# A change to a kernel

A Trainium2 kernel in raw Bass. Each change is traced through the code before it is run; then its result is given, and at the end why.

## The inputs

From the reference program:

~~~python
kernel_name = 'mk_xattn_ffn_d1_seqx_r2_847cc9'
~~~

The reference program's inputs, by name, type and shape:

~~~text
x: float32 [8, 512, 512]
ctx_1024: float32 [8, 512, 512]
mask_BxSxS2_bk1: bool [8, 512, 512]
L0_xattn_W_merge: float32 [512, 512]
L0_xattn_b_merge: float32 [512]
L0_ffn_clip_x: float32 [1]
L0_ffn_clip_down: float32 [1]
L0_ffn_w_gate: float32 [1408, 512]
L0_ffn_w_up: float32 [1408, 512]
L0_ffn_w_down: float32 [512, 1408]
~~~

## The kernel

This version passes the check below. Parts that the changes do not touch are left out, as marked.

~~~python
from contextlib import ExitStack
import concourse.bass as bass
from concourse import mybir
F32 = mybir.dt.float32
F32R = mybir.dt.float32r
F16 = mybir.dt.float16
BF16 = mybir.dt.bfloat16
U8 = mybir.dt.uint8
I8 = mybir.dt.int8
ALU = mybir.AluOpType
ACT = mybir.ActivationFunctionType
AX_X = mybir.AxisListType.X
ALL_MAX = bass.bass_isa.ReduceOp.max
P = 128
LOWEST = -3.0e38
MASKED = -2.0 ** 100
ROUND = 12582912.0
QMAX = 127.0
EPS = 1e-5
def cross_attention_ffn(nc, x, context, mask, w_merge, b_merge, clip_x, clip_down,
                        w_gate, w_up, w_down, out):
    B, L, D = x.shape
    I = w_gate.shape[0]
    T = L // P
    NI = I // P
    SCALE = float(D) ** -0.5
    DA = (NI + 1) // 2
# ... lines 28 to 32 left out
    x1_dram = nc.dram_tensor("x1_dram", (B, P, T * D), F32, kind="Internal").ap()
    h_dram = nc.dram_tensor("h_dram", (B, P, NI * L), F32, kind="Internal").ap()
    d_scale_dram = nc.dram_tensor("d_scale_dram", (T, P), F32, kind="Internal").ap()
    with ExitStack() as whole:
        def keep(name, shape, dt):
            return whole.enter_context(nc.sbuf_tensor(name, shape, dt))
# ... lines 39 to 51 left out
        x_back = whole.enter_context(nc.semaphore("x_back"))
        x_free = [whole.enter_context(nc.semaphore(f"x_free{i}")) for i in range(3)]
        def attention():
            with ExitStack() as ctx:
                def sb(name, shape, dt):
                    return ctx.enter_context(nc.sbuf_tensor(name, shape, dt))
                def pb(name, shape, dt):
                    return ctx.enter_context(nc.psum_tensor(name, shape, dt))
                def sem(name):
                    return ctx.enter_context(nc.semaphore(name))
# ... lines 62 to 74 left out
                WCOLS = max(4 * D, 2 * D + I)
# ... lines 76 to 127 left out
                def loads_of_x(n):
                    return 16 * (n // 3 + (n % 3 != 0))
                def c_loaded(n):
                    return 16 * (n // 2 + n % 2)
                def gu_tiles(n):
                    first = 3 * (n // 2) + 2 * (n % 2)
                    return range(first, min(first + 2 - n % 2, NI)) if n < B - 1 else range(0)
                def down_tile(n):
                    return n // 2 if n % 2 else None
                def gu_columns(n, g, i):
                    tiles = gu_tiles(n)
                    at = (g * len(tiles) + i - tiles[0]) * D
                    return slice(at, at + D)
                def down_columns(n):
                    at = 2 * len(gu_tiles(n)) * D
                    return slice(at, at + I)
                def w_columns(n):
                    return 2 * len(gu_tiles(n)) * D + (I if n % 2 else 0)
                def w_banks(n):
                    gu = [(g, i) for g in range(2) for i in gu_tiles(n)]
                    half = [("d", 0, DA), ("d", DA, NI)] if n % 2 else []
                    if not gu:
                        return [None, None, *half]
                    return [("gu", g, i) for g, i in gu] + half
                def through(n, count):
                    return sum(count(m) for m in range(n + 1))
                def banks_used(n):
                    return sum(b is not None for b in w_banks(n))
                def w_count(n, k):
                    return through(n - 1, banks_used) + sum(b is not None for b in w_banks(n)[:k + 1])
                def parts(n):
                    return (len(gu_tiles(n)) > 0) + n % 2
                def rounds(n):
                    return 2 * len(gu_tiles(n)) + n % 2
                def w_loads(n):
                    return 16 * (2 * (len(gu_tiles(n)) > 0) + n % 2)
# ... lines 164 to 166 left out
                def _(sp):
                    def load_c(n):
                        sp.dma_start(cx[n % 2][:], ctx_t[n]).then_inc(c_in[n % 2], 16)
                    def load_x(n):
                        sp.dma_start(xs[n % 3][:], x_t[n]).then_inc(x_in[n % 3], 16)
                    def load_mask(n):
                        sp.dma_start(mk[:], mask_t[n]).then_inc(mask_in, 16)
                    def load_w(n):
                        tiles = gu_tiles(n)
                        if len(tiles):
                            for g, w in enumerate((w_gate, w_up)):
                                at = gu_columns(n, g, tiles[0]).start
                                sp.dma_start(
                                    wst[:, at:at + len(tiles) * D].rearrange("p (t d) -> p t d", d=D),
                                    w[tiles[0] * P:(tiles[-1] + 1) * P, :].rearrange("(t p) d -> p t d", p=P)).then_inc(w_in, 16)
                        if n % 2:
                            r = down_tile(n)
                            sp.dma_start(wst[:, down_columns(n)], w_down[r * P:(r + 1) * P, :]).then_inc(w_in, 16)
                    def store_x1(n, t):
                        sp.wait_ge(x1_made, T * n + t + 1)
                        sp.dma_start(x1_dram[n].rearrange("p (t d) -> p t d", t=T)[:, t, :],
                                     xs[n % 3][:, t, :]).then_inc(x_free[n % 3], 16)
                    def store_scale(n):
                        r = down_tile(n)
                        sp.wait_ge(w_step, through(n, parts))
                        with nc.allow_non_contiguous_dma(reason="scales of a few rows"):
                            sp.dma_start(d_scale_dram[r].rearrange("(p a) -> p a", a=1),
                                         d_step[:, r:r + 1]).then_inc(scale_stored, 16)
# ... lines 195 to 238 left out
                def _(gp):
                    def make_mneg(n):
                        gp.wait_ge(mask_in, 16 * (n + 1))
                        if n:
                            gp.wait_ge(masked, T * n)
                        nc.gpsimd.tensor_scalar(mneg[:], mk[:], MASKED, None, ALU.mult).then_inc(mneg_made, 1)
                    def make_rstd1(n):
                        if n == 0:
                            for t in range(T):
                                gp.wait_ge(var1, t + 1)
                                nc.gpsimd.tensor_tensor(rstd1[:, t:t + 1], ve1[:, t:t + 1], minus_half[:, t:t + 1],
                                                        ALU.pow).then_inc(rstd1_made, 1)
                        else:
                            gp.wait_ge(var1, T + n)
                            nc.gpsimd.tensor_tensor(rstd1[:], ve1[:], minus_half[:], ALU.pow).then_inc(rstd1_made, 1)
                    def make_rstd2(m):
                        gp.wait_ge(var2, m + 1)
                        nc.gpsimd.tensor_tensor(ln2[:, m, 4 * T:5 * T], ve2[:, m, :], minus_half[:],
                                                ALU.pow).then_inc(rstd2_made, 1)
                    def add_bias(n):
                        if n == 0:
                            gp.wait_ge(const_in, 48)
                        for t in range(T):
                            gp.wait_ge(q_ready, T * n + t + 1)
                            nc.gpsimd.tensor_tensor(xs[n % 3][:, t, :], xs[n % 3][:, t, :], bias[:],
                                                    ALU.add).then_inc(resid_ready, 1)
                    def make_c_lo(n):
                        gp.wait_ge(c_hid, n + 1)
                        nc.gpsimd.tensor_tensor(c_lo[:], cx[n % 2][:], c_hi[:].bitcast(F32), ALU.subtract).then_inc(c_ready, 1)
                    nc.gpsimd.memset(minus_half[:], -0.5).then_inc(consts, 1)
                    nc.gpsimd.memset(ident[:], 0.0).then_inc(consts, 1)
                    gp.wait_ge(consts, 2)
                    nc.gpsimd.affine_select(out=ident[:], in_=ident[:], compare_op=ALU.not_equal, fill=1.0,
                                            base=0, pattern=[[-1, P]], channel_multiplier=1).then_inc(consts, 1)
                    gp.wait_ge(consts, 3)
                    nc.gpsimd.tensor_copy(ident16[:], ident[:]).then_inc(consts, 1)
                    make_rstd1(0)
                    make_mneg(0)
                    for n in range(B):
                        add_bias(n)
                        if n < B - 1:
                            make_rstd1(n + 1)
                            make_mneg(n + 1)
                        make_c_lo(n)
                        if n:
                            make_rstd2(n - 1)
                    make_rstd2(B - 1)
                @block.scalar
                def _(act):
                    def transposed_hi(n, g):
                        act.wait_ge(t_done, 2 * T * n + g + 1)
                        if n and g in (0, T):
                            act.wait_ge(s_done, T * n)
                        dst = cT_hi if g < T else qT_hi
                        r = slice(g % T * P, (g % T + 1) * P)
                        nc.scalar.activation(dst[:, :, r], tr[g % 4][:].rearrange("p (h l) -> p h l", h=T),
                                             ACT.Copy).then_inc(t_hi, 1)
                    def exps(n, t):
                        act.wait_ge(nmaxed, T * n + t + 1)
                        nc.scalar.activation(probs[t % 3][:], probs[t % 3][:], ACT.Exp, bias=nmax[:, t:t + 1],
                                             scale=SCALE, accum_out=rsum[:, t:t + 1]).then_inc(exped, 1)
                    def probs_hi(n, t):
                        act.wait_ge(rinved, T * n + t + 1)
                        if n and t == 0:
                            act.wait_ge(g_done, T * n)
                        nc.scalar.activation(p_hi[:, t, :], probs[t % 3][:], ACT.Copy,
                                             scale=rinv[:, t:t + 1]).then_inc(p_hid, 1)
                    def mixed_hi(n, k):
                        act.wait_ge(g_done, T * n + k + 1)
                        if n and k == 0:
                            act.wait_ge(o_done, T * n)
                        nc.scalar.activation(g_hi[:, k, :], mm[k][:], ACT.Copy).then_inc(g_hid, 1)
                    def merge_hi(k):
                        act.wait_ge(wm_done, k + 1)
                        nc.scalar.activation(wm_hi[:, k, :], tr[k][:], ACT.Copy).then_inc(wm_hid, 1)
                    def norm1(n, t):
                        act.wait_ge(nmr1_made, n + T if n else t + 1)
                        if n and t == 0:
                            act.wait_ge(t_done, 2 * T * n)
                        nc.scalar.activation(qn[:, t, :], xs[n % 3][:, t, :], ACT.Identity, bias=nmr1[:, t:t + 1],
                                             scale=rstd1[:, t:t + 1]).then_inc(q_ready, 1)
                    def context_hi(n):
                        if n:
                            act.wait_ge(c_in[n % 2], c_loaded(n))
                            act.wait_ge(o_done, T * n)
                        else:
                            for t in range(T):
                                act.wait_ge(c0_in[t], 16)
                        nc.scalar.activation(c_hi[:], cx[n % 2][:], ACT.Copy).then_inc(c_hid, 1)
                    def weights_round(n):
                        act.wait_ge(w_inved, through(n, parts))
# ... lines 330 to 340 left out
                    def weights_out(n, k):
# ... lines 342 to 347 left out
                        if kind == "gu":
                            nc.scalar.activation(gu_T[:, a, :, b * P:(b + 1) * P],
                                                 held[:, 0:D].rearrange("p (h r) -> p h r", h=T),
                                                 ACT.Copy).then_inc(w_out, 1)
                        else:
                            r = down_tile(n)
                            nc.scalar.activation(wd_T[:, a:b, r * P:(r + 1) * P],
                                                 held[:, 0:(b - a) * P].rearrange("p (i r) -> p i r", r=P),
                                                 ACT.Copy).then_inc(w_out, 1)
                    act.wait_ge(consts, 4)
                    nc.scalar.activation(expc[:, 0:1], minus_half[:, 0:1], ACT.Exp).then_inc(warmed, 1)
# ... lines 359 to 408 left out
                def _(dve):
                    def transposed_lo(n, g):
                        dve.wait_ge(t_hi, 2 * T * n + g + 1)
                        hi, lo = (cT_hi, cT_lo) if g < T else (qT_hi, qT_lo)
                        r = slice(g % T * P, (g % T + 1) * P)
                        nc.vector.tensor_tensor(lo[:, :, r], tr[g % 4][:].rearrange("p (h l) -> p h l", h=T),
                                                hi[:, :, r].bitcast(F32), ALU.subtract).then_inc(t_lo, 1)
                    def merge_lo(k):
                        dve.wait_ge(wm_hid, k + 1)
                        nc.vector.tensor_tensor(wm_lo[:, k, :], tr[k][:], wm_hi[:, k, :].bitcast(F32),
                                                ALU.subtract).then_inc(wm_ready, 1)
                    def first_norm(t):
                        dve.wait_ge(x0_in[t], 16)
                        nc.vector.bn_stats(st1[:, t, :], xs[0][:, t, :]).then_inc(stat1, 1)
                        dve.wait_ge(stat1, t + 1)
                        nc.vector.bn_aggr(mv1[:, t, :], st1[:, t, :]).then_inc(mean1, 1)
                        dve.wait_ge(mean1, t + 1)
                        nc.vector.tensor_scalar_add(ve1[:, t:t + 1], mv1[:, t, 1:2], EPS).then_inc(var1, 1)
                    def first_bias(t):
                        dve.wait_ge(rstd1_made, t + 1)
                        nc.vector.scalar_tensor_tensor(nmr1[:, t:t + 1], mv1[:, t, 0:1], -1.0, rstd1[:, t:t + 1], ALU.mult,
                                                       ALU.mult).then_inc(nmr1_made, 1)
                    def row_stats1(n, a, b):
                        if a == 0:
                            dve.wait_ge(x_in[n % 3], loads_of_x(n))
                        for t in range(a, b):
                            nc.vector.bn_stats(st1[:, t, :], xs[n % 3][:, t, :]).then_inc(stat1, 1)
                        if b < T:
                            return
                        dve.wait_ge(stat1, T * (n + 1))
                        for t in range(T):
                            nc.vector.bn_aggr(mv1[:, t, :], st1[:, t, :]).then_inc(mean1, 1)
                        dve.wait_ge(mean1, T * (n + 1))
                        nc.vector.tensor_scalar_add(ve1[:], mv1[:, :, 1], EPS).then_inc(var1, 1)
                    def row_bias1(n):
                        dve.wait_ge(rstd1_made, n + T)
                        dve.wait_ge(q_ready, T * n)
                        nc.vector.scalar_tensor_tensor(nmr1[:], mv1[:, :, 0], -1.0, rstd1[:], ALU.mult,
                                                       ALU.mult).then_inc(nmr1_made, 1)
                    def mask_and_max(n, t):
                        dve.wait_ge(s_done, T * n + t + 1)
                        if t == 0:
                            dve.wait_ge(mneg_made, n + 1)
                        if t >= 3:
                            dve.wait_ge(p_ready, T * n + t - 2)
                        nc.vector.tensor_tensor_reduce(
                            out=probs[t % 3][:], in0=mm[t][:], in1=mneg[:, t, :], scale=1.0, scalar=LOWEST,
                            op0=ALU.add, op1=ALU.max, accum_out=rmax[:, t:t + 1]).then_inc(masked, 1)
                        dve.wait_ge(masked, T * n + t + 1)
                        nc.vector.tensor_scalar(nmax[:, t:t + 1], rmax[:, t:t + 1], -SCALE, None,
                                                ALU.mult).then_inc(nmaxed, 1)
                    def invert_sum(n, t):
                        dve.wait_ge(exped, T * n + t + 1)
                        nc.vector.reciprocal(rinv[:, t:t + 1], rsum[:, t:t + 1]).then_inc(rinved, 1)
                    def probs_lo(n, t):
                        dve.wait_ge(p_hid, T * n + t + 1)
                        nc.vector.scalar_tensor_tensor(p_lo[:, t, :], probs[t % 3][:], rinv[:, t:t + 1],
                                                       p_hi[:, t, :].bitcast(F32), ALU.mult,
                                                       ALU.subtract).then_inc(p_ready, 1)
                    def add_residual(m, k):
                        dve.wait_ge(o_done, T * m + k + 1)
                        dve.wait_ge(resid_ready, T * m + k + 1)
                        nc.vector.tensor_tensor_reduce(
                            out=xs[m % 3][:, k, :], in0=mm[k][:], in1=xs[m % 3][:, k, :], scale=1.0, scalar=LOWEST,
                            op0=ALU.add, op1=ALU.max, accum_out=ln2[:, m, 2 * T + k:2 * T + k + 1]).then_inc(x1_made, 1)
                    def row_stats2(m, k):
                        dve.wait_ge(x1_made, T * m + k + 1)
                        nc.vector.bn_stats(st2[:, k, :], xs[m % 3][:, k, :]).then_inc(stat2, 1)
                    def row_min2(m, k):
                        nc.vector.tensor_reduce(ln2[:, m, 3 * T + k:3 * T + k + 1], xs[m % 3][:, k, :], AX_X,
                                                ALU.min).then_inc(min2, 1)
                    def means(m):
                        return ln2[:, m, 0:2 * T].rearrange("p (t two) -> p t two", two=2)
                    def aggregate2(m, k):
                        dve.wait_ge(stat2, T * m + k + 1)
                        nc.vector.bn_aggr(ln2[:, m, 2 * k:2 * k + 2], st2[:, k, :]).then_inc(row2_made, 1)
                    def variances2(m):
                        dve.wait_ge(row2_made, T * (m + 1))
                        nc.vector.tensor_scalar_add(ve2[:, m, :], means(m)[:, :, 1], EPS).then_inc(var2, 1)
                    def mixed_lo(n, k):
                        dve.wait_ge(g_hid, T * n + k + 1)
                        nc.vector.tensor_tensor(g_lo[:, k, :], mm[k][:], g_hi[:, k, :].bitcast(F32),
                                                ALU.subtract).then_inc(g_ready, 1)
# ... lines 492 to 518 left out
                    def weights16(n):
                        dve.wait_ge(w_rounded, through(n, rounds))
                        cols = slice(0, w_columns(n))
                        nc.vector.tensor_copy(wst16[:, cols], w8[:, cols]).then_inc(w16, 1)
                    def clip_factors():
                        dve.wait_ge(clip_exp, 1)
                        nc.vector.tensor_scalar_add(expc[:], expc[:], 1.0).then_inc(clip_add, 1)
                        dve.wait_ge(clip_add, 1)
                        nc.vector.reciprocal(sig127[:], expc[:]).then_inc(clip_rec, 1)
                        dve.wait_ge(clip_rec, 1)
                        nc.vector.tensor_scalar(sig127[:], sig127[:], 1.0 / QMAX, None, ALU.mult).then_inc(clip_made, 1)
# ... lines 530 to 624 left out
                @block.tensor
                def _(pe):
                    def transposes(n, g):
                        if g < T:
                            if n == 0:
                                pe.wait_ge(c0_in[g], 16)
                            else:
                                pe.wait_ge(c_in[n % 2], c_loaded(n))
                                if n == 1:
                                    pe.wait_ge(wm_ready, g + 1)
                                elif w_banks(n - 2)[g] is not None:
                                    pe.wait_ge(w_out, w_count(n - 2, g))
                            src = cx[n % 2]
                        else:
                            pe.wait_ge(q_ready, T * n + g - T + 1)
                            pe.wait_ge(t_lo, 2 * T * n + g - T + 1)
                            src = qn
                        for h in range(T):
                            last = nc.tensor.transpose(tr[g % 4][:, h * P:(h + 1) * P],
                                                       src[:, g % T, h * P:(h + 1) * P], ident[:])
                        last.then_inc(t_done, 1)
                    def product(bank, a_hi, a_lo, b_hi, b_lo, m, done, split=None, before=0):
                        cols = slice(m * P, (m + 1) * P)
                        for t in range(T):
                            if m == 0 and split is not None:
                                pe.wait_ge(split, before + t + 1)
                            nc.tensor.matmul(bank[:], a_hi[:, t, cols], b_hi[:, t, :], start=t == 0, stop=False)
                            nc.tensor.matmul(bank[:], a_hi[:, t, cols], b_lo[:, t, :], start=False, stop=False)
                            last = nc.tensor.matmul(bank[:], a_lo[:, t, cols], b_hi[:, t, :], start=False,
                                                    stop=t == T - 1)
                        last.then_inc(done, 1)
                    def scores(n, k):
                        if n:
                            pe.wait_ge(g_ready, T * (n - 1) + k + 1)
                        pe.wait_ge(t_lo, 2 * T * n + T + k + 1)
                        product(mm[k], qT_hi, qT_lo, cT_hi, cT_lo, k, s_done)
                    def merged(m, k):
                        if k == 0:
                            pe.wait_ge(c_ready, m + 1)
                        if m < B - 1:
                            pe.wait_ge(masked, T * (m + 1) + k + 1)
                        product(mm[k], c_hi, c_lo, g_hi, g_lo, k, o_done, g_ready, T * m)
                    def mixed(n, k):
                        if n:
                            pe.wait_ge(x1_made, T * (n - 1) + k + 1)
                        elif k == 0:
                            pe.wait_ge(wm_ready, T)
                        product(mm[k], p_hi, p_lo, wm_hi, wm_lo, k, g_done, p_ready, T * n)
                    def weights(n, k):
                        bank = w_banks(n)[k]
                        if bank is None:
                            return
                        pe.wait_ge(w16, n + 1)
                        if n < B - 1:
                            pe.wait_ge(t_lo, 2 * T * (n + 1) + T + k + 1)
                        elif w_banks(n - 1)[k] is not None:
                            pe.wait_ge(w_out, w_count(n - 1, k))
                        held = tr[k][:].bitcast(F16)
                        kind, a, b = bank
# ... lines 684 to 687 left out
                        for h in range(blocks):
                            last = nc.tensor.transpose(held[:, h * P:(h + 1) * P],
                                                       wst16[:, at + h * P:at + (h + 1) * P], ident16[:])
                        last.then_inc(w_done, 1)
                    def merge_transpose(k):
                        if k == 0:
                            pe.wait_ge(wm_in, 16)
                        for o in range(T):
                            last = nc.tensor.transpose(tr[k][:, o * P:(o + 1) * P],
                                                       xs[2][:, o, k * P:(k + 1) * P], ident[:])
                        last.then_inc(wm_done, 1)
                    pe.wait_ge(consts, 4)
                    for g in range(T):
                        transposes(0, g)
# ... lines 702 to 730 left out
        def ffn():
            SLOTS = 5
            SPILL = B - SLOTS
            MAXED = ((0, 2, 4), (2, 4, 5), (4, 6, 7), (6, 8, 8), (8, NI - 1, NI - 1), (NI - 1, NI, NI - 1))
            NM = len(MAXED)
            PIECES = ((0, 1), (1, 3), (3, 6), (6, NI))
            NP = len(PIECES)
            with ExitStack() as ctx:
                def sb(name, shape, dt):
                    return ctx.enter_context(nc.sbuf_tensor(name, shape, dt))
                def pb(name, shape, dt):
                    return ctx.enter_context(nc.psum_tensor(name, shape, dt))
                def sem(name):
                    return ctx.enter_context(nc.semaphore(name))
                hid = sb("hid", [P, SLOTS + 1, NI * L], F32)
# ... lines 746 to 751 left out
                SILU_AT = [i % 2 for i in range(NI - 1)] + [(NI - 1) % 2 if NI % 2 == 0 else 2]
# ... lines 753 to 770 left out
                gu = [pb(f"gu{i}", [P, 512], F32) for i in range(6)]
                tp = [pb(f"tp{i}", [P, 512], F32) for i in range(2)]
                yb = [*gu, *tp]
                x_in = [sem("fx_in0"), sem("fx_in1")]
                far_made = sem("far_made")
                top_made, top_turned, top_found, top_spread, top_back = (
                    sem("top_made"), sem("top_turned"), sem("top_found"), sem("top_spread"), sem("top_back"))
                top_all, scaled, inverted, q_set, mul_set = (
                    sem("top_all"), sem("scaled"), sem("inverted"), sem("q_set"), sem("mul_set"))
                own_affine = sem("own_affine")
                affine, ints, turned, xT_out = sem("affine"), sem("ints"), sem("turned"), sem("xT_out")
                gate_done, up_done, silu_done, hidden = (
                    sem("gate_done"), sem("up_done"), sem("silu_done"), sem("hidden"))
                hmaxed, hrun, slot_free, slot_back = sem("hmaxed"), sem("hrun"), sem("slot_free"), [sem(f"slot_back{i}") for i in range(SPILL)]
                h_rounded, h_int, down_done = sem("h_rounded"), sem("h_int"), sem("down_done")
                r_in, stored = [sem(f"r_in{i}") for i in range(4)], [sem(f"stored{i}") for i in range(4)]
                y_scaled, y_added, pool_end = sem("y_scaled"), sem("y_added"), sem("pool_end")
                warmed = sem("f_warmed")
                passed = sem("f_passed")
                block = ctx.enter_context(nc.Block())
                mean = ln2[:, :, 0:2 * T].rearrange("p b (t two) -> p b t two", two=2)[:, :, :, 0]
                rstd = ln2[:, :, 4 * T:5 * T]
                def rows(a):
                    return a[:].rearrange("p (b t) -> p b t", t=T)
                def static(n, k):
                    return isinstance(n, int) and n == k
                def times(n, p, k=16):
                    return k * ((n - p) // 2 + 1) if isinstance(n, int) else (k // 2) * (n + 2 - p)
                def slot2(s):
                    return (s + SPILL - 2) % SLOTS
                batch2 = [B - 2, B - 1, *range(SPILL, B - 2), *range(SPILL)]
                assert all(slot2(s) == batch2[s] % SLOTS for s in range(SLOTS))
                def steps(engine, step, peel):
                    for n in range(peel):
                        step(n, n % 2)
                    with engine.Fori(0, (B - 2 * peel) // 2) as j:
                        step(2 * j + peel, peel % 2)
                        step(2 * j + peel + 1, (peel + 1) % 2)
                    for n in range(B - peel, B):
                        step(n, n % 2)
                @block.sync
                def _(sp):
                    sp.sem_inc(slot_free, 16 * SLOTS)
                    def load(b, p, done):
                        sp.dma_start(xr[p][:], x1_dram[b].rearrange("p (t d) -> p t d", t=T)).then_inc(done[p], 16)
                    sp.wait_ge(x_free[2], 64 * len(range(2, B, 3)))
                    sp.wait_ge(x_free[1], 64 * len(range(1, B, 3)))
                    load(1, 1, x_in)
                    for b in range(SPILL):
                        for n in (2 * b, 2 * b + 1):
                            sp.wait_ge(affine, T * (n + 1))
                            if n == 0:
                                sp.wait_ge(own_affine, T // 2)
                            load(n + 2, n % 2, x_in)
                        sp.wait_ge(hrun, b + 1)
                        sp.dma_start(h_dram[b], hid[:, b, :]).then_inc(slot_free, 16)
                        sp.wait_ge(slot_free, 16 * (SLOTS + b + 1))
                    def load_residual(s):
                        sp.dma_start(ring[s % 4][:], x1_dram[batch2[s]].rearrange("p (t d) -> p t d", t=T)).then_inc(r_in[s % 4], 16)
                    sp.wait_ge(hidden, NI * B)
                    load_residual(2)
                    load_residual(3)
                    for s in range(B):
                        if s < SPILL:
                            sp.wait_ge(h_rounded, NP * (s + 1))
                            sp.dma_start(hid[:, slot2(s), :], h_dram[s]).then_inc(slot_back[s], 16)
                        if 0 < s <= B - 4:
                            sp.wait_ge(stored[(s - 1) % 4], 16 * ((s - 1) // 4 + 1))
                            load_residual(s + 3)
                        if s < B - 1:
                            sp.wait_ge(y_added, T * (s + 1))
                            sp.dma_start(out_t[batch2[s]], ring[s % 4][:]).then_inc(stored[s % 4], 16)
                        else:
                            for t in range(T):
                                sp.wait_ge(y_added, T * s + t + 1)
                                sp.dma_start(out_t[batch2[s]][:, t, :], ring[s % 4][:, t, :]).then_inc(stored[s % 4], 16)
                    for i in range(3):
                        sp.wait_ge(stored[i], 32)
                    sp.wait_ge(stored[3], 16 * (T + 1))
                @block.gpsimd
                def _(gp):
                    gp.wait_ge(hrun, B)
                    nc.gpsimd.partition_all_reduce(top[:], hmax[:, NM:NM + 1], P, ALL_MAX).then_inc(top_all, 1)
                    gp.wait_ge(top_all, 1)
                    nc.gpsimd.tensor_tensor(done0[:], top[:], top[:], ALU.mult).then_inc(pool_end, 1)
                @block.scalar
                def _(act):
                    def layer_norm(b, p):
                        if static(b, 0):
                            act.wait_ge(x_back, 16)
                            act.wait_ge(q_set, 2)
                        else:
                            act.wait_ge(x_in[p], times(b, p) - 16 * (1 - p))
                            act.wait_ge(ints, 2 * b)
                        for t in range(T // 2 if static(b, 0) else T):
                            nc.scalar.activation(y8[:, t, :], xr[p][:, t, :], ACT.Identity,
                                                 bias=q_add[:, bass.ds(T * b + t, 1)],
                                                 scale=q_mul[:, bass.ds(T * b + t, 1)]).then_inc(
                                                     affine, 2 if static(b, 0) else 1)
                    def take_xT(b, p):
                        for g in range(1 if static(b, 0) else 2):
                            act.wait_ge(turned, 2 * b + g + 1)
                            nc.scalar.activation(xT[p][:, 2 * g:2 * g + 2, :].rearrange("p h l -> p (h l)"),
                                                 tp[g][:].bitcast(F16), ACT.Copy).then_inc(xT_out, 1)
                    def take_gate(b, i):
                        act.wait_ge(gate_done, NI * b + i + 1)
                        if not static(b, 0) or i >= 2:
                            act.wait_ge(hidden, NI * b + i - 1)
                        elif static(b, 0):
                            act.wait_ge(mul_set, 1)
                        nc.scalar.activation(silu[SILU_AT[i]], gu[2 * (i % 3)][:], ACT.Silu,
                                             scale=gu_mul[:, 0, i:i + 1]).then_inc(silu_done, 1)
                    nc.scalar.activation(spare[:], clips[:, 0:1], ACT.Silu).then_inc(warmed, 1)
                    layer_norm(0, 0)
                    take_xT(0, 0)
                    def step(b, p):
                        last = static(b, B - 1)
                        for i in range(NI):
                            take_gate(b, i)
                            if i == 0 and not last:
                                layer_norm(b + 1, 1 - p)
                            if i == 8 and not last:
                                take_xT(b + 1, 1 - p)
                    steps(act, step, 1)
                    def round_hidden(s):
                        if s >= SLOTS:
                            act.wait_ge(slot_back[s - SLOTS], 16)
                        for k, (a, b) in enumerate(PIECES):
                            if s:
                                act.wait_ge(h_int, NP * (s - 1) + k + 1)
                            nc.scalar.activation(h8[:, a:b, :].rearrange("p i l -> p (i l)"),
                                                 hid[:, slot2(s), a * L:b * L], ACT.Copy,
                                                 scale=inv[:, 1:2]).then_inc(h_rounded, 1)
                    act.wait_ge(inverted, 2)
                    for s in range(B):
                        round_hidden(s)
                @block.vector
                def _(dve):
                    def scale_of(i, largest):
                        nc.vector.tensor_tensor(scl[:, i:i + 1], largest, sig127[:, i:i + 1],
                                                ALU.mult).then_inc(scaled, 1)
                        dve.wait_ge(scaled, i + 1)
                        nc.vector.reciprocal(inv[:, i:i + 1], scl[:, i:i + 1]).then_inc(inverted, 1)
# ... lines 914 to 917 left out
                    dve.wait_ge(top_turned, 1)
                    nc.vector.tensor_reduce(top_one[:], tp[0][0:1, 0:P], AX_X, ALU.max).then_inc(top_found, 1)
                    dve.wait_ge(top_found, 1)
                    nc.vector.tensor_copy(top_row[:], top_one[:].to_broadcast([1, P])).then_inc(top_spread, 1)
                    dve.wait_ge(top_back, 1)
                    scale_of(0, tp[1][:, 0:1])
                    dve.wait_ge(inverted, 1)
                    nc.vector.tensor_scalar(rows(q_mul), rstd, inv[:, 0:1], None, ALU.mult).then_inc(q_set, 1)
                    dve.wait_ge(q_set, 1)
                    nc.vector.scalar_tensor_tensor(rows(q_add), mean, -1.0, rows(q_mul), ALU.mult,
                                                   ALU.mult).then_inc(q_set, 1)
                    dve.wait_ge(q_set, 2)
                    def quantise(b, k):
                        half = 1 - k if static(b, 0) else k
                        part = slice(half * T // 2, (half + 1) * T // 2)
                        if static(b, 0) and half == 1:
                            dve.wait_ge(own_affine, T // 2)
                        else:
                            dve.wait_ge(affine, T if static(b, 0) else T * b + (half + 1) * T // 2)
                        if not static(b, 0):
                            dve.wait_ge(turned, 2 * b)
                        nc.vector.tensor_copy(xi[:, part, :], y8[:, part, :]).then_inc(ints, 1)
                    def make_hidden(b, i):
                        dve.wait_ge(silu_done, NI * b + i + 1)
                        dve.wait_ge(up_done, NI * b + i + 1)
                        if i == 0:
                            dve.wait_ge(slot_free, 16 * b + 16)
                        nc.vector.scalar_tensor_tensor(hid[:, b % SLOTS, i * L:(i + 1) * L], gu[2 * (i % 3) + 1][:],
                                                       gu_mul[:, 1, i:i + 1], silu[SILU_AT[i]], ALU.mult,
                                                       ALU.mult).then_inc(hidden, 1)
                    def largest_hidden(b, k):
                        lo, hi, _ = MAXED[k]
                        dve.wait_ge(hidden, NI * b + hi)
                        dve.sem_inc(passed, 1)
                        nc.vector.tensor_reduce(hmax[:, k:k + 1], hid[:, b % SLOTS, lo * L:hi * L], AX_X,
                                                ALU.max, apply_absolute_value=True).then_inc(hmaxed, 1)
                    dve.wait_ge(x_back, 16)
                    for t in range(T // 2, T):
                        nc.vector.tensor_scalar(y8[:, t, :], xr[0][:, t, :], q_mul[:, t:t + 1], q_add[:, t:t + 1],
                                                ALU.mult, ALU.add).then_inc(own_affine, 1)
                    quantise(0, 0)
                    quantise(0, 1)
                    nc.vector.tensor_scalar(gu_mul[:], gu_scale[:], scl[:, 0:1], None, ALU.mult).then_inc(mul_set, 1)
                    dve.wait_ge(turned, 2)
                    nc.vector.tensor_copy(xT[0][:, 2:4, :].rearrange("p h l -> p (h l)"),
                                          tp[1][:].bitcast(F16)).then_inc(xT_out, 1)
                    def step(b, p):
                        last = static(b, B - 1)
                        for i in range(NI):
                            make_hidden(b, i)
                            if i in (2, 3) and not last:
                                quantise(b + 1, i - 2)
                            for k, (_, _, after) in enumerate(MAXED):
                                if i == after:
                                    largest_hidden(b, k)
                        dve.wait_ge(hmaxed, NM * (b + 1))
                        nc.vector.tensor_reduce(hmax[:, NM:NM + 1], hmax[:], AX_X, ALU.max).then_inc(hrun, 1)
                    steps(dve, step, 1)
                    dve.wait_ge(top_all, 1)
                    scale_of(1, top[:])
                    nc.vector.tensor_scalar(d_mul[:], d_scale[:], scl[:, 1:2], None, ALU.mult).then_inc(mul_set, 1)
                    def widen_hidden(s):
                        for k, (a, b) in enumerate(PIECES):
                            dve.wait_ge(h_rounded, NP * s + k + 1)
                            if k == 0 and s >= 2:
                                dve.wait_ge(down_done, T * (s - 1))
                            nc.vector.tensor_copy(hq[s % 2][:, a:b, :], h8[:, a:b, :]).then_inc(h_int, 1)
                    def scale(s, t):
                        dve.wait_ge(down_done, T * s + t + 1)
                        if s == 0:
                            dve.wait_ge(mul_set, 2)
                        if t == T - 1:
                            dve.wait_ge(y_added, T * s + 1)
                        elif t == 0 and s:
                            dve.wait_ge(y_added, T * s)
                        nc.vector.tensor_tensor(yd[:, t % 3, :], yb[T * (s % 2) + t][:], d_mul[:], ALU.mult).then_inc(y_scaled, 1)
                    def add(s, t):
                        dve.wait_ge(y_scaled, T * s + t + 1)
                        if t == 0 and s >= 2:
                            dve.wait_ge(r_in[s % 4], 16 * (s // 4 + (s % 4 >= 2)))
                        r = ring[s % 4][:, t, :]
                        nc.vector.tensor_tensor(r, yd[:, t % 3, :], r, ALU.add).then_inc(y_added, 1)
                    def finish(s):
                        for t in range(T):
                            scale(s, t)
                            if t:
                                add(s, t - 1)
                        add(s, T - 1)
                    for s in range(B):
                        widen_hidden(s)
                        if s:
                            finish(s - 1)
                    finish(B - 1)
                @block.tensor
                def _(pe):
                    def turn(b, p):
                        for g in range(2):
                            if not static(b, 0):
                                pe.wait_ge(xT_out, 2 * (b - 1) + g + 1)
                            bank = tp[g][:].bitcast(F16)
                            for k in range(T):
                                if g == 0 and k % (T // 2) == 0:
                                    pe.wait_ge(ints, 2 * b + k // (T // 2) + 1)
                                t = (k + T // 2) % T if static(b, 0) else k
                                for h in range(2):
                                    last = nc.tensor.transpose(bank[:, h * L + t * P:h * L + (t + 1) * P],
                                                               xi[:, t, (2 * g + h) * P:(2 * g + h + 1) * P],
                                                               ident16[:])
                            last.then_inc(turned, 1)
                    def gate_up(b, p, i):
                        if i == 0:
                            pe.wait_ge(xT_out, 2 * (b + 1))
                        before = i - 3 if i >= 3 else max(k for k in range(NI) if k % 3 == i) - NI
                        if before >= 0 or not static(b, 0):
                            pe.wait_ge(hidden, NI * b + before + 1)
                        for g, done in enumerate((gate_done, up_done)):
                            for h in range(T):
                                last = nc.tensor.matmul(gu[2 * (i % 3) + g][:], gu_T[:, g, h, i * P:(i + 1) * P],
                                                        xT[p][:, h, :], start=h == 0, stop=h == T - 1)
                            last.then_inc(done, 1)
                    pe.wait_ge(top_made, 1)
                    nc.tensor.transpose(tp[0][0:1, 0:P], tops[:], ident[:]).then_inc(top_turned, 1)
                    pe.wait_ge(top_spread, 1)
                    nc.tensor.transpose(tp[1][:, 0:1], top_row[:], ident[0:1, 0:1]).then_inc(top_back, 1)
                    turn(0, 0)
                    def step(b, p):
                        for i in range(NI):
                            gate_up(b, p, i)
                            if i == 6 and not static(b, B - 1):
                                turn(b + 1, 1 - p)
                    steps(pe, step, 1)
                    def down(s):
                        order = [(i, t) for t in range(T) for i in range(NI)]
                        if s == 0:
                            order.sort()
                        begin = {a: k for k, (a, b) in enumerate(PIECES)}
                        waited = set()
                        for i, t in order:
                            if i in begin and i not in waited:
                                waited.add(i)
                                pe.wait_ge(h_int, NP * s + begin[i] + 1)
                            if i == 0:
                                if s < 2:
                                    pe.wait_ge(hidden, NI * B)
                                else:
                                    pe.wait_ge(y_scaled, T * (s - 2) + t + 1)
                            last = nc.tensor.matmul(yb[T * (s % 2) + t][:], hq[s % 2][:, i, t * P:(t + 1) * P],
                                                    wd_T[:, i, :], start=i == 0, stop=i == NI - 1)
                            if i == NI - 1:
                                last.then_inc(down_done, 1)
                    for s in range(B):
                        down(s)
        attention()
        ffn()
_INS = ['x', 'ctx_1024', 'mask_BxSxS2_bk1', 'L0_xattn_W_merge', 'L0_xattn_b_merge', 'L0_ffn_clip_x',
        'L0_ffn_clip_down', 'L0_ffn_w_gate', 'L0_ffn_w_up', 'L0_ffn_w_down']
_OUTS = [((8, 512, 512), 'float32')]
def kernel(**inputs):
# ... lines 1076 to 1081 left out
    for name in _INS:
        a = _np.ascontiguousarray(inputs[name])
        arrays[f"in_{name}_dram"] = a
        args.append(nc.dram_tensor(f"in_{name}_dram", a.shape, _mybir.dt.from_np(a.dtype), kind="ExternalInput").ap())
    for i, (shape, dtype) in enumerate(_OUTS):
        dt = _mybir.dt.from_np(_np.dtype(dtype))
        args.append(nc.dram_tensor(f"out_{i}_dram", shape, dt, kind="ExternalOutput").ap())
# ... lines 1089 to 1093 left out
~~~

## The check

Each version is built for the chip and then run in the instruction-level simulator with its race detector on. The run must end, and the outputs must be finite and agree with the reference within bounds. A version can fail by a data race, a semaphore race, a deadlock, NaN or inf, wrong values, a read of memory that it has not written, or a refusal by the build. The simulator fills memory that was never written with NaN and refuses most reads of bytes that still belong to an earlier tile.

## Change 1, to the kernel above

~~~diff
--- before.py
+++ after.py
@@ -779,6 +779,7 @@
                     sem("top_all"), sem("scaled"), sem("inverted"), sem("q_set"), sem("mul_set"))
                 own_affine = sem("own_affine")
                 affine, ints, turned, xT_out = sem("affine"), sem("ints"), sem("turned"), sem("xT_out")
+                xT_in = [sem("xT_in0"), sem("xT_in1")]
                 gate_done, up_done, silu_done, hidden = (
                     sem("gate_done"), sem("up_done"), sem("silu_done"), sem("hidden"))
                 hmaxed, hrun, slot_free, slot_back = sem("hmaxed"), sem("hrun"), sem("slot_free"), [sem(f"slot_back{i}") for i in range(SPILL)]
@@ -816,15 +817,21 @@
                     sp.wait_ge(x_free[2], 64 * len(range(2, B, 3)))
                     sp.wait_ge(x_free[1], 64 * len(range(1, B, 3)))
                     load(1, 1, x_in)
-                    for b in range(SPILL):
-                        for n in (2 * b, 2 * b + 1):
-                            sp.wait_ge(affine, T * (n + 1))
-                            if n == 0:
-                                sp.wait_ge(own_affine, T // 2)
+                    sp.wait_ge(affine, T)
+                    sp.wait_ge(own_affine, T // 2)
+                    load(2, 0, x_in)
+                    for n in range(1, B):
+                        sp.wait_ge(affine, T * (n + 1))
+                        if n + 2 < B:
                             load(n + 2, n % 2, x_in)
-                        sp.wait_ge(hrun, b + 1)
-                        sp.dma_start(h_dram[b], hid[:, b, :]).then_inc(slot_free, 16)
-                        sp.wait_ge(slot_free, 16 * (SLOTS + b + 1))
+                        sp.wait_ge(ints, 2 * (n + 1))
+                        for t in range(T):
+                            sp.dma_start_transpose(xT[n % 2][:, :, t * P:(t + 1) * P], xi[:, t, :]).then_inc(xT_in[n % 2], 16)
+                        if n <= SPILL:
+                            sp.wait_ge(hrun, n)
+                            if n > 1:
+                                sp.wait_ge(slot_free, 16 * (SLOTS + n - 1))
+                            sp.dma_start(h_dram[n - 1], hid[:, n - 1, :]).then_inc(slot_free, 16)
                     def load_residual(s):
                         sp.dma_start(ring[s % 4][:], x1_dram[batch2[s]].rearrange("p (t d) -> p t d", t=T)).then_inc(r_in[s % 4], 16)
                     sp.wait_ge(hidden, NI * B)
@@ -868,10 +875,9 @@
                                                  scale=q_mul[:, bass.ds(T * b + t, 1)]).then_inc(
                                                      affine, 2 if static(b, 0) else 1)
                     def take_xT(b, p):
-                        for g in range(1 if static(b, 0) else 2):
-                            act.wait_ge(turned, 2 * b + g + 1)
-                            nc.scalar.activation(xT[p][:, 2 * g:2 * g + 2, :].rearrange("p h l -> p (h l)"),
-                                                 tp[g][:].bitcast(F16), ACT.Copy).then_inc(xT_out, 1)
+                        act.wait_ge(turned, 1)
+                        nc.scalar.activation(xT[p][:, 0:2, :].rearrange("p h l -> p (h l)"),
+                                             tp[0][:].bitcast(F16), ACT.Copy).then_inc(xT_out, 1)
                     def take_gate(b, i):
                         act.wait_ge(gate_done, NI * b + i + 1)
                         if not static(b, 0) or i >= 2:
@@ -889,8 +895,6 @@
                             take_gate(b, i)
                             if i == 0 and not last:
                                 layer_norm(b + 1, 1 - p)
-                            if i == 8 and not last:
-                                take_xT(b + 1, 1 - p)
                     steps(act, step, 1)
                     def round_hidden(s):
                         if s >= SLOTS:
@@ -927,15 +931,17 @@
                     nc.vector.scalar_tensor_tensor(rows(q_add), mean, -1.0, rows(q_mul), ALU.mult,
                                                    ALU.mult).then_inc(q_set, 1)
                     dve.wait_ge(q_set, 2)
-                    def quantise(b, k):
+                    def quantise(b, k, p=1):
                         half = 1 - k if static(b, 0) else k
                         part = slice(half * T // 2, (half + 1) * T // 2)
                         if static(b, 0) and half == 1:
                             dve.wait_ge(own_affine, T // 2)
                         else:
                             dve.wait_ge(affine, T if static(b, 0) else T * b + (half + 1) * T // 2)
-                        if not static(b, 0):
-                            dve.wait_ge(turned, 2 * b)
+                        if static(b, 1):
+                            dve.wait_ge(turned, 2)
+                        elif not static(b, 0):
+                            dve.wait_ge(xT_in[1 - p], times(b, 1 + p, 64) - 64 * p)
                         nc.vector.tensor_copy(xi[:, part, :], y8[:, part, :]).then_inc(ints, 1)
                     def make_hidden(b, i):
                         dve.wait_ge(silu_done, NI * b + i + 1)
@@ -966,7 +972,7 @@
                         for i in range(NI):
                             make_hidden(b, i)
                             if i in (2, 3) and not last:
-                                quantise(b + 1, i - 2)
+                                quantise(b + 1, i - 2, 1 - p)
                             for k, (_, _, after) in enumerate(MAXED):
                                 if i == after:
                                     largest_hidden(b, k)
@@ -1012,8 +1018,6 @@
                 def _(pe):
                     def turn(b, p):
                         for g in range(2):
-                            if not static(b, 0):
-                                pe.wait_ge(xT_out, 2 * (b - 1) + g + 1)
                             bank = tp[g][:].bitcast(F16)
                             for k in range(T):
                                 if g == 0 and k % (T // 2) == 0:
@@ -1026,7 +1030,10 @@
                             last.then_inc(turned, 1)
                     def gate_up(b, p, i):
                         if i == 0:
-                            pe.wait_ge(xT_out, 2 * (b + 1))
+                            if static(b, 0):
+                                pe.wait_ge(xT_out, 2)
+                            else:
+                                pe.wait_ge(xT_in[p], times(b, p, 64) - 64 * (1 - p))
                         before = i - 3 if i >= 3 else max(k for k in range(NI) if k % 3 == i) - NI
                         if before >= 0 or not static(b, 0):
                             pe.wait_ge(hidden, NI * b + before + 1)
@@ -1043,8 +1050,6 @@
                     def step(b, p):
                         for i in range(NI):
                             gate_up(b, p, i)
-                            if i == 6 and not static(b, B - 1):
-                                turn(b + 1, 1 - p)
                     steps(pe, step, 1)
                     def down(s):
                         order = [(i, t) for t in range(T) for i in range(NI)]
~~~

### Trace

1. The hunks, in order.
 - Semaphores: `xT_in`, a pair, is added.
 - SP: loads are restructured. Each batch n = 1..7 gets four `dma_start_transpose` from `xi[:, t, :]` into `xT[n % 2][:, :, t*P:(t+1)*P]`. Spills of `hid` move to n = 1..3.
 - ACT `take_xT`: only bank `tp[0]` for batch 0; the call inside `step` is gone.
 - DVE `quantise`: takes a parity `p`. Its wait on `turned` becomes `turned` 2 for a static batch 1, and a count on `xT_in[1 - p]` for later batches. The caller passes `1 - p`.
 - PE: `turn` loses its `xT_out` wait, `gate_up` waits on `xT_out` 2 or on `xT_in[p]`, and `turn(b + 1, ...)` leaves `step`.

2. Sizes. The output shape gives B = 8, L = 512, D = 512, so T = 4 and SPILL = 3. `gu_tiles` of n = 0..6 runs 0-1, 2, 3-4, 5, 6-7, 8, 9-10, so NI = 11 if all tiles are covered. `steps(..., 1)` runs step(0, 0), then a `Fori(0, 3)` with step(2j+1, 1) and step(2j+2, 0), then step(7, 1).

3. Is the transpose legal? `tp[0][:].bitcast(F16)` is copied into `xT`, and `xi` goes through `ident16`, so 2-byte data is the fit. The queue is SP, the destination is SBUF, and 128 partitions is a multiple of 16, which matches the limits in the Trainium skill's "DMA: Bandwidth & Descriptors". All transposes come from SP, one stream. The old PE code put `xi[:, t, (2g+h)*P...]` at block 2g+h, column t*P; a [128, 512] to [128, 4, 128] transpose has the same destination layout. The Trainium skill does not say how the builder treats the three-dimensional output, and no printed line refuses it.

4. SP loads. Before the loop come `affine` 4 (two ACT increments of 2) and `own_affine` 2, then load(2, 0). At n = 1, `affine` 8 precedes load(3, 1); at n = 5, load(7, 1). n = 6 and 7 load nothing. Each `xr` buffer is reloaded only after its reader, and `layer_norm` counts are unchanged.

5. Can a transpose overwrite `xT[n % 2]` while PE reads it for batch n-2? SP waits `ints` 2(n+1). That is raised by `quantise(n, 1)`, issued by DVE in step n-1 at i = 3, after `make_hidden(n-1, 3)` waited `up_done` 11(n-1)+4. PE matmuls complete in order, so batch n-2 is finished. Closed by `dve.wait_ge(up_done, NI * b + i + 1)`.

6. The PE wait for batch b, in `gate_up`: `times(b, p, 64) - 64 * (1 - p)`. In the loop `times` is 32*(b + 2 - p).
 - b = 1, p = 1: 32*2 - 0 = 64. Batch 1 supplies four DMAs of 16, 64 in all.
 - b = 2, p = 0: 32*4 - 64 = 64. Batch 2 is the first on `xT_in[0]`, 64.
 - b = 7, static, p = 1: 64*(6//2 + 1) = 256, for batches 1, 3, 5, 7.
 These agree, and they fix the unit at 64 per batch. Each wait names the complete total of its four DMAs.

7. Batch 0. ACT copies `tp[0]` after `turned` 1 and DVE copies `tp[1]` after `turned` 2, so `xT_out` reaches 2, and PE waits 2. `quantise(1, ...)` in step(0, 0) has integer b = 1 and takes the branch `turned` 2, so PE has finished with `xi`. Both are met.

8. Does `quantise(b, k, p)` wait for exactly batch b-1's transposes? The line is `dve.wait_ge(xT_in[1 - p], times(b, 1 + p, 64) - 64 * p)`. The first symbolic call is step(2j+1, 1) with j = 0, which issues `quantise(2, 0, 0)`, since `1 - p` = 0. The semaphore is `xT_in[1]`, the right one for batch 1. `isinstance(n, int)` is false for a batch formed from the `Fori` variable, so the second branch of `times` is used: 32*(2 + 2 - 1) = 96, and 64*p is 0. The wait is for 96.
 That branch equals the integer one only when n and p share parity; here n = 2 and the argument is 1. The integer branch would have floored to 64*(1//2 + 1) = 64.

9. Can `xT_in[1]` reach 96 at that point? Only transposes of odd batches raise it. Batch 1 gives 64. The next are batch 3's, which SP issues after `sp.wait_ge(ints, 8)`. `ints` stands at 4 after batches 0 and 1, and only `quantise(2, ...)` and `quantise(3, ...)` would raise it to 8. SP halts even earlier, at n = 2 on `ints` 6, which the blocked instruction itself must feed. No other line increments `xT_in`.

10. What the rest does then. DVE stands in step b = 1 at i = 2. ACT can run only until its waits on `hidden` are unmet. PE stops in batch 1 on `hidden` and never reaches batch 2's wait. SP has passed n = 1: `hrun` 1 was met by the end of batch 0, the spill of `hid[:, 0, :]` was issued, and it then waits for `ints` 6. The cycle is DVE on `xT_in[1]`, SP on `ints`, DVE.

11. The odd case, if it could be reached: `quantise(3, 0, 1)` waits `xT_in[0]` >= 32*(3 + 2 - 2) - 64 = 32, while batch 2's full count is 64. By itself that wait would let DVE overwrite `xi` with two of the four transposes possibly unfinished. It sits after step 8 in DVE order, so it is never executed.

12. The remaining places: spills. n = 1 issues at once, n = 2 waits `slot_free` 96, n = 3 waits 112. DVE's `slot_free` 16b+16 asks 96, 112, 128 for b = 5, 6, 7, each supplied by one spill. The batch 7 wait also places `h_dram[2]` before its later reload. Nothing fails there.

13. Weighing. The even-batch wait of step 8 is unmeetable on every schedule, during the second batch of the feed-forward part. Before it, the first transposes read `xi` after `ints` 4 and write a fresh `xT[1]`, in order. The low count of step 11 lies behind the stop. The residual doubt is whether the build accepts the transposed output form. The forecast is a hang with DVE waiting for 96 on a semaphore that stays at 64.

Verdict before the run: it deadlocks (chance of passing: 4 in 100).

### Result

The version deadlocked.

~~~text
DeadlockException: Deadlock detected!
simulate(): machine quiescent with 27 timeline(s) still parked — deadlock:
  core 0 I-3882: parked on SemWait { wait: SyncWait { sync_type: semaphore, id: 185, ant_name: Some("ints"), wait_mode: sem_ge_imm, wait_value: Some(6), wait_reg: None }, receive_overhead_ns: 0 }
  core 0 I-3971: parked on SemWait { wait: SyncWait { sync_type: semaphore, id: 195, ant_name: Some("hrun"), wait_mode: sem_ge_imm, wait_value: Some(8), wait_reg: None }, receive_overhead_ns: 35 }
  core 0 I-4112: parked on SemWait { wait: SyncWait { sync_type: semaphore, id: 193, ant_name: Some("hidden"), wait_mode: sem_ge_reg, wait_value: None, wait_reg: Some("Activation_tmp_4098") }, receive_overhead_ns: 8 }
  core 0 I-4490: parked on SemWait { wait: SyncWait { sync_type: semaphore, id: 189, ant_name: Some("xT_in1"), wait_mode: sem_ge_reg, wait_value: None, wait_reg: Some("DVE_tmp_4487") }, receive_overhead_ns: 7 }
  core 0 I-5260: parked on SemWait { wait: SyncWait { sync_type: semaphore, id: 193, ant_name: Some("hidden"), wait_mode: sem_ge_reg, wait_value: None, wait_reg: Some("PE_tmp_5257") }, receive_overhead_ns: 29 }
[cut]
~~~

## Trying a fix

Steps 8 and 9 found this fault: the parked DVE wait on `xT_in1` is the unreachable 96 from `quantise`, and SP's `ints` 6 is the other half. The repair must supply 64 per finished transpose batch at both parities; the message is cut.

~~~diff
--- before.py
+++ after.py
@@ -942,5 +942,5 @@
                             dve.wait_ge(turned, 2)
                         elif not static(b, 0):
-                            dve.wait_ge(xT_in[1 - p], times(b, 1 + p, 64) - 64 * p)
+                            dve.wait_ge(xT_in[1 - p], times(b - 1, 1 - p, 64) - 64 * p)
                         nc.vector.tensor_copy(xi[:, part, :], y8[:, part, :]).then_inc(ints, 1)
                     def make_hidden(b, i):
~~~

The symbolic count becomes 32 * (b - p): 64, 64, 128, 128, 192, 192 for batches 2 to 7, the complete total of the preceding batch's transposes. This also raises the low odd count of step 11. The PE counts already fit. The remaining risk is what the deadlock hid: the layout of the transposed output, or a race in later batches. SP's spill order and `slot_free` counts recount cleanly, so a pass is likely. Chance of passing: 86 in 100.

The patched version passed the check.

The run bears out the counts at both loop parities and settles the two doubts that the try left open, the layout of the transposed output and a race in the later batches; the patched version was not run on a chip. The patch cures the fault: from batch 2 on, each `quantise` waits for exactly the full count of the preceding batch's transposes, which read `xi`. The four transposes of a batch already posted 64, so the repair had to ask for 64 per batch rather than supply it. It adds no order beyond that and gives up no overlap or part of the change. No second place needs mending.

## Why change 1 failed

The deciding rule comes from the code: a wait must not exceed what can be posted before it. Before the change, `turned` protected `xi`: `quantise` waited for 2 * b on one semaphore that PE raised twice per batch, so no parity entered the count.

A chip would hang too, since the missing increments depend on the blocked instruction (not run).

The trace in hindsight. The forecast of a deadlock was right, and steps 8 and 9 decided it. The message also bears out step 10's stop of ACT and PE on `hidden`.

Step 11 is false in "two of the four transposes possibly unfinished". The 32 is right, but the four DMAs share one semaphore, and by the Trainium skill's "DMA: Bandwidth & Descriptors" partial increments of several can make up that count, so by that wait alone all four may be unfinished. This low count was not reached; the patched version waits for 64 there.

Step 2's 11 tiles rest on the guess "if all tiles are covered". The runs settle step 3's open doubt: the build accepts the transposed output form, and the passing outputs show its layout to be right.

To carry over. When a wait-count helper gains a caller for another batch's semaphore, evaluate its symbolic branch for both loop parities, and compare each value with two counts: the increments that can be posted before the waiting instruction, which it must not exceed, and the full count of the work it waits for, which it must not fall below.
